# A change to a kernel

A Trainium2 kernel in Tile for eight cores. Each change is traced through the code before it is run; then its result is given, and at the end why.

## The inputs

From the reference program:

~~~python
kernel_name = 'mk_cond_resid_d2_seqx_r2_f8fc12'
~~~

The reference program's inputs, by name, type and shape, before any split over the cores:

~~~text
x: bfloat16 [4, 1024, 512]
cond_2048: bfloat16 [4, 1024]
L0_cond_W_in: bfloat16 [2048, 512]
L0_cond_W_conv: bfloat16 [1024, 1, 4]
L0_cond_b_conv: bfloat16 [1024]
L0_cond_ln_g: bfloat16 [1024]
L0_cond_ln_b: bfloat16 [1024]
L0_cond_W_xproj: bfloat16 [48, 1024]
L0_cond_W_dt: bfloat16 [16, 16]
L0_cond_b_dt: bfloat16 [16]
L0_cond_A_log: bfloat16 [16]
L0_cond_D: bfloat16 [1024]
L0_cond_W_out: bfloat16 [512, 1024]
L1_cond_q_weight: bfloat16 [512, 512]
L1_cond_k_weight: bfloat16 [512, 512]
L1_cond_v_weight: bfloat16 [512, 512]
L1_cond_w_weight: bfloat16 [512, 512]
L1_cond_u_weight: bfloat16 [512, 512]
~~~

## The kernel

This version passes the check below.

~~~python
from concourse import mybir, bass
from concourse.libnrt import PhysicalAddress
from concourse.kernels.custom_comms.subchip_allgather import plan
from concourse.kernels.custom_comms.operand import DstId, remote_transfer
dt = mybir.dt
A = mybir.AluOpType
AF = mybir.ActivationFunctionType
BF, FH, F32 = dt.bfloat16, dt.float16, dt.float32
NCH = 8
def input_shard_spec():
    ba = ("core_a", "core_b")
    return {
        "x": (ba, None, None),
        "cond_2048": (ba, None),
        "L0_cond_W_conv": ("hbm", None, None),
        "L0_cond_b_conv": ("hbm",),
        "L0_cond_ln_g": ("hbm",),
        "L0_cond_ln_b": ("hbm",),
        "L0_cond_D": ("hbm",),
        "L0_cond_W_xproj": (None, "hbm"),
    }
def pair_send(tc, cc, sem, out, src):
    for arm in tc.SwitchCoreId([mybir.EngineType.Pool], n=128):
        me = plan(2, arm.node_id_4 & 1)[arm.pa.phys]
        (w,) = [w for w in me.writes if w.dst != me.phys]
        pa = PhysicalAddress.from_phys(w.dst)
        cc.remote_dma_fused([
            remote_transfer(
                dst_ids=[DstId(rid=pa.rid, pnc=pa.pnc)],
                dma_engine_mask=w.engines,
                remote_sem=sem.sem,
                src=src(me.rank),
                dst=out,
            )
        ])
def kernel(tc, ins, outs):
    nc = tc.nc
    V, S, G, T, Y = nc.vector, nc.scalar, nc.gpsimd, nc.tensor, nc.sync
    x, cond = ins["x"], ins["cond_2048"]
    W_in = ins["L0_cond_W_in"]
    pid = nc.partition_id()
    par = pid % 2
    sc_dram = nc.dram_tensor("cp_scratch", [NCH, 1, 16, 128], FH)
    import contextlib
    with contextlib.ExitStack() as st:
        ec = st.enter_context
        cst = ec(tc.sbuf_pool(name="cst", bufs=1))
        natp = ec(tc.sbuf_pool(name="natp", bufs=3))
        wk2 = ec(tc.sbuf_pool(name="wk2", bufs=2))
        wk3 = ec(tc.sbuf_pool(name="wk3", bufs=3))
        psv = ec(tc.psum_pool(name="psv", bufs=3))
        psm = ec(tc.psum_pool(name="psm", bufs=2))
        est_r = [cst.tile([128, 206 if j == 0 else 106], F32, name=f"est_r{j}") for j in range(4)]
        yx = [cst.tile([128, 4, 128], BF, name=f"yx{c}") for c in range(4)]
        gath = [nc.dram_tensor(f"gath{j}", [8, 128, 512], BF) if j < 2 else cst.tile([128, 8, 512], BF, name=f"gath{j}") for j in range(4)]
        kvx = [cst.tile([128, 2, 512], BF, name=f"kvx{c}") for c in range(4)]
        shared = [t[:] for t in est_r] + [t[:] for t in yx] + [t[:] for t in kvx] + [g[:] for g in gath]
        cc = ec(tc.collective(replica_groups=[list(range(8))], shared_outs=shared, sems=17))
        sem_st, sem_y, sem_kv, sem_o = (cc.sems[4 * i:4 * i + 4] for i in range(4))
        mode = {"tail": True}
        def mm_ps(name="mm", dtype=F32, n=512):
            if mode["tail"]:
                return psv.tile([128, 2 * n], dtype, tag="pv", name=name)
            return psm.tile([128, n], dtype, tag="mm", name=name)
        idf = cst.tile([128, 128], F32, name="idf")
        idb = cst.tile([128, 128], BF, name="idb")
        tri = cst.tile([128, 128], BF, name="tri")
        onesb = cst.tile([128, 128], BF, name="onesb")
        G.memset(idf[:], 1.0)
        G.affine_select(out=idf[:], in_=idf[:], compare_op=A.is_equal, fill=0.0, base=0, pattern=[[-1, 128]], channel_multiplier=1)
        V.tensor_copy(idb[:], idf[:])
        G.memset(onesb[:], 1.0)
        G.affine_select(out=tri[:], in_=onesb[:], compare_op=A.is_ge, fill=0.0, base=0, pattern=[[1, 128]], channel_multiplier=-1)
        idh = cst.tile([128, 128], FH, name="idh")
        V.tensor_copy(idh[:], idf[:])
        zer = cst.tile([64, 128], F32, name="zer")
        V.memset(zer[:], 0.0)
        lneg = cst.tile([128, 128], FH, name="lneg")
        lpos = cst.tile([128, 128], FH, name="lpos")
        V.memset(lneg[:], -1.0)
        V.memset(lpos[:], 2.0)
        phalf = cst.tile([128, 32], F32, name="phalf")
        nhalf = cst.tile([128, 32], F32, name="nhalf")
        V.memset(phalf[:], 0.5)
        V.memset(nhalf[:], -0.5)
        x_sb = [wk2.tile([128, 2, 512], BF, tag="x_sb", name="x_sb")]
        xo = [cst.tile([128, 512], BF, name=f"xo{j}") for j in range(4)]
        xv = x[0].rearrange("(j c p) f -> j p c f", p=128, c=2)
        Y.dma_start(out=x_sb[0][:], in_=xv[0])
        win_nat = []
        def load_win(q):
            n = natp.tile([128, 4, 512], BF, tag="nat", name="win_nat")
            Y.dma_start(out=n[:], in_=W_in[bass.ds(q * 1024 + par * 512, 512), :].rearrange("(m p) k -> p m k", p=128))
            win_nat.append(n)
        load_win(0)
        wu = wk2.tile([128, 512], BF, tag="Tc", name="wu")
        V.memset(wu[:], 1.0)
        ps = psv.tile([128, 1024], F32, tag="pv", name="warm")
        for i in range(14):
            T.matmul(ps[:, (i % 2) * 512:(i % 2) * 512 + 512], wu[:, 0:128], wu[:], start=True, stop=True)
        rows = cst.tile([24, 128], BF, name="rows")
        Y.dma_start(out=rows[0:4, :], in_=cond[0, bass.ds(par * 512, 512)].rearrange("(m p) -> m p", p=128))
        Y.dma_start(out=rows[4:8, :], in_=ins["L0_cond_b_conv"].rearrange("(m p) -> m p", p=128))
        Y.dma_start(out=rows[8:12, :], in_=ins["L0_cond_ln_g"].rearrange("(m p) -> m p", p=128))
        Y.dma_start(out=rows[12:16, :], in_=ins["L0_cond_ln_b"].rearrange("(m p) -> m p", p=128))
        Y.dma_start(out=rows[16:20, :], in_=cond[0, 512:1024].rearrange("(m p) -> m p", p=128))
        Y.dma_start(out=rows[20:24, :], in_=cond[0, 0:512].rearrange("(m p) -> m p", p=128))
        wcv_b = cst.tile([128, 4, 4], BF, name="wcv_b")
        Y.dma_start(out=wcv_b[:], in_=ins["L0_cond_W_conv"].rearrange("(m p) o j -> p m (o j)", p=128))
        wx_nat = wk2.tile([48, 512], BF, tag="yo", name="wx_nat")
        Y.dma_start(out=wx_nat[:], in_=ins["L0_cond_W_xproj"][:, :])
        wxd_nat = wk2.tile([16, 512], BF, tag="yo", name="wxd_nat")
        Y.dma_start(out=wxd_nat[:], in_=ins["L0_cond_W_xproj"][32:48, :])
        wdt_nat = cst.tile([16, 16], BF, name="wdt_nat")
        Y.dma_start(out=wdt_nat[:], in_=ins["L0_cond_W_dt"][:, :])
        load_win(1)
        gbb = wk2.tile([64, 512], BF, tag="dw", name="gbb")
        V.memset(gbb[:], 0.0)
        D_bc = cst.tile([128, 512], BF, name="D_bc")
        for r in range(2):
            Y.dma_start(out=gbb[32 * r:32 * r + 1, :], in_=ins["L0_cond_ln_g"][:].unsqueeze(0))
            Y.dma_start(out=gbb[32 * r + 1:32 * r + 2, :], in_=ins["L0_cond_ln_b"][:].unsqueeze(0))
        al_bc = cst.tile([128, 16], BF, name="al_bc")
        bdt_bc = cst.tile([128, 16], BF, name="bdt_bc")
        Y.dma_start(out=al_bc[:], in_=ins["L0_cond_A_log"][:].partition_broadcast(128))
        Y.dma_start(out=bdt_bc[:], in_=ins["L0_cond_b_dt"][:].partition_broadcast(128))
        x_sb.append(wk2.tile([128, 2, 512], BF, tag="x_sb", name="x_sb"))
        Y.dma_start(out=x_sb[1][:], in_=xv[1])
        Y.dma_start(out=D_bc[:], in_=ins["L0_cond_D"][:].partition_broadcast(128))
        s_bc = cst.tile([128, 1, 512], BF, name="s_bc")
        Y.dma_start(out=s_bc[:, 0], in_=cond[0, 0:512].partition_broadcast(128))
        ps = mm_ps("cols_ps", BF, 1024)
        T.transpose(ps[:, 0:24], rows[:], idb[0:24, 0:24])
        cols = cst.tile([128, 24], F32, name="cols")
        V.tensor_copy(cols[:], ps[:, 0:24])
        te, bc, gc, bcol, s2c, s1c = (cols[:, 4 * i:4 * i + 4] for i in range(6))
        s1sq, s2sq = cst.tile([128, 4], BF, name="s1sq"), cst.tile([128, 4], BF, name="s2sq")
        V.tensor_tensor(s1sq[:], s1c, s1c, A.mult)
        V.tensor_tensor(s2sq[:], s2c, s2c, A.mult)
        wcv = cst.tile([128, 4, 4], F32, name="wcv")
        V.tensor_copy(wcv[:], wcv_b[:])
        diag = cst.tile([128, 4, 4, 128], BF, name="diag")
        for m in range(4):
            for j in range(4):
                G.tensor_scalar(diag[:, m, j], idb[:], wcv[:, m, j:j + 1], None, A.mult)
        dg = cst.tile([128, 4, 128], BF, name="dg")
        for m in range(4):
            V.tensor_scalar(dg[:, m], idb[:], gc[:, m:m + 1], None, A.mult)
        gb = cst.tile([64, 512], FH, name="gb")
        V.tensor_copy(gb[:], gbb[:])
        onesf = cst.tile([64, 128], F32, name="onesf")
        V.memset(onesf[:], 1.0)
        winT = cst.tile([128, 4, 1024], BF, tag="winT", name="winT")
        def win_transpose(q):
            for h in range(2):
                ps = mm_ps("wT", BF, 1024)
                for k in range(2 * h, 2 * h + 2):
                    for m in range(4):
                        T.transpose(ps[:, (k % 2) * 512 + m * 128:(k % 2) * 512 + m * 128 + 128], win_nat[q][:, m, k * 128:k * 128 + 128], idb[:])
                (V.tensor_copy if h else S.copy)(winT[:, 2 * h:2 * h + 2, q * 512:q * 512 + 512], ps[:, 0:1024].rearrange("p (k o) -> p k o", k=2))
        win_transpose(0)
        wdtT_ps = mm_ps("wdtT", BF, 1024)
        T.transpose(wdtT_ps[0:16, 0:16], wdt_nat[:], idb[0:16, 0:16])
        wdtT = cst.tile([16, 16], BF, name="wdtT")
        V.tensor_copy(wdtT[:], wdtT_ps[0:16, 0:16])
        wxT = cst.tile([128, 4, 48], F32, name="wxT")
        ps = mm_ps("wxT_ps", BF, 1024)
        for m in range(4):
            T.transpose(ps[:, m * 32:m * 32 + 32], wx_nat[0:32, m * 128:m * 128 + 128], idb[0:32, 0:32])
        V.tensor_copy(wxT[:, :, 0:32], ps[:, 0:128].rearrange("p (m j) -> p m j", m=4))
        ps = mm_ps("wxd_ps")
        for m in range(4):
            T.matmul(ps[:, m * 16:m * 16 + 16], wxd_nat[:, m * 128:m * 128 + 128], wdtT[:], start=True, stop=True)
        V.tensor_copy(wxT[:, :, 32:48], ps[:, 0:64].rearrange("p (m j) -> p m j", m=4))
        WW = cst.tile([128, 4, 100], BF, name="WW")
        Wsq = cst.tile([128, 4, 2], BF, name="Wsq")
        V.memset(Wsq[:], 1.0)
        V.memset(WW[:], 1.0)
        for m in range(4):
            g1, b1 = gc[:, m:m + 1], bcol[:, m:m + 1]
            V.tensor_scalar(WW[:, m, 0:48], wxT[:, m], g1, None, A.mult)
            V.tensor_scalar(WW[:, m, 51:99], wxT[:, m], b1, None, A.mult)
            V.tensor_scalar(WW[:, m, 49:50], g1, g1, None, A.mult)
            V.tensor_scalar(WW[:, m, 50:51], g1, b1, None, A.mult)
            V.tensor_scalar(WW[:, m, 99:100], b1, b1, None, A.mult)
            V.tensor_scalar(Wsq[:, m, 1:2], g1, g1, None, A.mult)
        est0 = cst.tile([128, 206], F32, name="est0")
        ps = mm_ps("csum")
        for m in range(4):
            T.matmul(ps[:, 0:100], onesb[:], WW[:, m], start=(m == 0), stop=(m == 3))
        V.tensor_copy(est0[:, 106:206], ps[:, 0:100])
        Anc = cst.tile([128, 16], F32, name="Anc")
        cs = cst.tile([128, 100], F32, name="cs")
        xr_prev = [None]
        chunk = [dict() for _ in range(NCH)]
        blk = [dict() for _ in range(4)]
        def stage_a(j):
            B = blk[j]
            if j > 1:
                x_sb.append(wk2.tile([128, 2, 512], BF, tag="x_sb", name="x_sb"))
                Y.dma_start(out=x_sb[j][:], in_=xv[j])
                yield
            xT = cst.tile([128, 4, 256], BF, tag="xT", name="xT")
            ps = mm_ps("xT_ps", BF, 1024)
            for k in range(4):
                for c in range(2):
                    T.transpose(ps[:, k * 256 + c * 128:k * 256 + c * 128 + 128], x_sb[j][:, c, k * 128:k * 128 + 128], idb[:])
            S.copy(xT[:], ps[:, 0:1024].rearrange("p (k t) -> p k t", k=4))
            xr = wk2.tile([128, 4, 259], BF, tag="xr", name="xr")
            if j == 0:
                V.memset(xr[:, :, 0:3], 0.0)
            else:
                G.tensor_copy(xr[:, :, 0:3], xr_prev[0][:, :, 256:259])
            xr_prev[0] = xr
            yield
            for m in range(4):
                ps = mm_ps("xr_ps")
                for k in range(4):
                    T.matmul(ps[:, 0:256], winT[:, k, m * 128:m * 128 + 128], xT[:, k], start=(k == 0), stop=(k == 3))
                S.activation(xr[:, m, 3:259], ps[:, 0:256], AF.Identity, bias=te[:, m:m + 1])
                yield
            xc = wk2.tile([128, 4, 256], BF, tag="xc", name="xc")
            for m in range(4):
                ps = mm_ps("cv_ps")
                for jj in range(4):
                    T.matmul(ps[:, 0:256], diag[:, m, jj], xr[:, m, jj:jj + 256], start=(jj == 0), stop=(jj == 3))
                S.activation(xc[:, m], ps[:, 0:256], AF.Silu, bias=bc[:, m:m + 1])
                yield
            B["xc"] = xc
            sq = cst.tile([128, 4, 256], BF, tag="sq", name="sq")
            S.activation(sq[:], xc[:], AF.Square)
            yield
            es = est0 if j == 0 else wk2.tile([128, 106], F32, tag="est", name="est")
            for c in range(2):
                ps = mm_ps("st_ps")
                for m in range(4):
                    T.matmul(ps[:, 0:51], xc[:, m, c * 128:c * 128 + 128], WW[:, m, 0:51], start=(m == 0), stop=(m == 3))
                for m in range(4):
                    T.matmul(ps[:, 51:53], sq[:, m, c * 128:c * 128 + 128], Wsq[:, m], start=(m == 0), stop=(m == 3))
                S.copy(es[:, c * 53:c * 53 + 53], ps[:, 0:53])
                yield
            B["es"] = es
            pair_send(tc, cc, sem_st[j], est_r[j][:], lambda r: es[:])
            yield
            if j == 0:
                win_transpose(1)
            sg = wk3.tile([128, 4, 256], BF, tag="sg", name="sg")
            for m in range(4):
                if m == 1:
                    cc.wait_inc(sem_st[j], 8, acquire=[est_r[j][:]])
                ps = mm_ps("g_ps")
                for k in range(4):
                    T.matmul(ps[:, 0:256], winT[:, k, 512 + m * 128:512 + m * 128 + 128], xT[:, k], start=(k == 0), stop=(k == 3))
                S.activation(sg[:, m], ps[:, 0:256], AF.Silu)
                yield
            B["sg"] = sg
        def stage_a2(j):
            B = blk[j]
            er = est_r[j]
            if j == 0:
                G.tensor_tensor(cs[:], er[:, 106:206], B["es"][:, 106:206], A.add)
                G.tensor_tensor(cs[:, 83:99], cs[:, 83:99], bdt_bc[:], A.add)
                S.activation(Anc[:], al_bc[:], AF.Tanh)
                G.tensor_scalar(Anc[:], Anc[:], -0.01, None, A.mult)
            E = V if j == 0 else G
            stt = wk2.tile([128, 2, 53], F32, tag="stt", name="stt")
            E.tensor_tensor(stt[:].rearrange("p c k -> p (c k)"), er[:, 0:106], B["es"][:, 0:106], A.add)
            w = wk2.tile([128, 12, 2], F32, tag="stw", name="stw")
            mu, var, rstd, n2, t1, t2, nm = (w[:, i] for i in range(7))
            pre = wk2.tile([128, 4, 2, 32], F32, tag="pre", name="pre")
            G.memset(pre[:], 1.0)
            E.tensor_scalar(mu, stt[:, :, 48], 1.0 / 1024, None, A.mult)
            E.tensor_tensor(t1, mu, mu, A.mult)
            E.tensor_scalar(var, stt[:, :, 51], 1.0 / 1024, 1e-5, A.mult, A.add)
            E.tensor_tensor(var, var, t1, A.subtract)
            E.tensor_scalar(var, var, 1e-5, None, A.max)
            G.tensor_tensor(rstd, var, nhalf[:, 0:2], A.pow)
            E.tensor_tensor(pre[:, 3, :, 1], var, rstd, A.mult)
            E.tensor_scalar(pre[:, 3, :, 0], mu, -1.0, None, A.mult)
            yield
            E.tensor_scalar(t2, t1, cs[:, 49:50], None, A.mult)
            E.tensor_tensor(t2, t2, stt[:, :, 52], A.add)
            E.tensor_tensor(t1, mu, stt[:, :, 49], A.mult)
            E.tensor_scalar(t1, t1, -2.0, None, A.mult)
            E.tensor_tensor(t2, t2, t1, A.add)
            E.tensor_tensor(t2, t2, rstd, A.mult)
            E.tensor_scalar(t1, mu, cs[:, 50:51], None, A.mult)
            E.tensor_tensor(t1, stt[:, :, 50], t1, A.subtract)
            E.tensor_scalar(t1, t1, 2.0, None, A.mult)
            E.tensor_tensor(t2, t2, t1, A.add)
            E.tensor_tensor(t2, t2, rstd, A.mult)
            E.tensor_scalar(t2, t2, cs[:, 99:100], None, A.add)
            E.tensor_scalar(t2, t2, 0.0, 1.0, A.max, A.min)
            G.tensor_tensor(nm, t2, phalf[:, 0:2], A.pow)
            yield
            for c in range(2):
                p0 = pre[:, 0:3, c, 0:16]
                cs3 = cs[:, 0:48].rearrange("p (i d) -> p i d", i=3)
                cb3 = cs[:, 51:99].rearrange("p (i d) -> p i d", i=3)
                E.tensor_scalar(p0, cs3, mu[:, c:c + 1], None, A.mult)
                E.tensor_tensor(p0, stt[:, c, 0:48].rearrange("p (i d) -> p i d", i=3), p0, A.subtract)
                E.tensor_scalar(p0, p0, rstd[:, c:c + 1], None, A.mult)
                E.tensor_tensor(p0, p0, cb3, A.add)
                E.tensor_scalar(pre[:, 0, c, 0:16], pre[:, 0, c, 0:16], nm[:, c:c + 1], None, A.mult)
            yield
            yield
            S.activation(pre[:, 2], pre[:, 2], AF.Tanh)
            for c in range(2):
                E.tensor_tensor(pre[:, 2, c, 0:16], pre[:, 2, c, 0:16], Anc[:], A.mult)
            E.tensor_scalar(pre[:, 2], pre[:, 2], 1.0, None, A.add)
            yield
            yield
            ps = mm_ps("prT_ps")
            for i in range(4):
                T.transpose(ps[0:64, i * 128:i * 128 + 128], pre[:, i].rearrange("p c d -> p (c d)"), idf[:])
            rw = wk2.tile([48, 128], FH, tag="rw", name="rw")
            bca = wk2.tile([48, 3, 128], F32, tag="bca", name="bca")
            S.copy(bca[:], ps[0:48, 0:384].rearrange("p (i t) -> p i t", i=3))
            S.copy(rw[:], ps[0:48, 384:512])
            bT, cT, aT = (bca[:, i] for i in range(3))
            yield
            Pp = wk2.tile([48, 128], F32, tag="Pp", name="Pp")
            rP = wk2.tile([48, 128], F32, tag="rP", name="rP")
            V.tensor_tensor_scan(Pp[:], aT, zer[0:48, :], 1.0, A.mult, A.add)
            V.reciprocal(rP[:], Pp[:])
            bdP = wk2.tile([48, 128], F32, tag="bdP", name="bdP")
            V.tensor_tensor(bdP[:], bT, rP[:], A.mult)
            pk = wk2.tile([48, 2, 128], FH, tag="pk", name="pk")
            V.tensor_scalar(pk[:, 0], rP[:], 10.0, None, A.mult)
            V.tensor_tensor(pk[:, 1], cT, Pp[:], A.mult)
            bdb = wk2.tile([48, 128], FH, tag="bdb", name="bdb")
            G.tensor_copy(bdb[:], bdP[:])
            for c in range(2):
                Y.dma_start(out=sc_dram[2 * j + c, 0], in_=pk[32 * c:32 * c + 16, 1])
            pe = wk2.tile([48, 48], F32, tag="pe", name="pe")
            G.tensor_scalar(pe[:], idf[0:48, 0:48], Pp[:, 127:128], None, A.mult)
            yield
            ps2 = mm_ps("bd_ps")
            T.transpose(ps2[:, 0:48], bdP[:], idf[0:48, 0:48])
            T.matmul(ps2[:, 64:112], onesf[0:48, :], pe[:], start=True, stop=True)
            nbd = wk2.tile([128, 48], F32, tag="nbd", name="nbd")
            S.mul(nbd[:], ps2[:, 0:48], -1.0)
            Pe = wk2.tile([128, 48], F32, tag="Pe", name="Pe")
            S.copy(Pe[:], ps2[:, 64:112])
            for c in range(2):
                C = chunk[2 * j + c]
                C["Pe"], C["nbd"] = Pe[:, 32 * c:32 * c + 16], nbd[:, 32 * c:32 * c + 16]
                C["lim"] = pk[32 * c:32 * c + 16, 0]
                C["bdb"], C["cP"], C["rw"], C["rstd"] = bdb[32 * c:32 * c + 16], pk[32 * c:32 * c + 16, 1], rw[32 * c:32 * c + 2], rstd[:, c:c + 1]
            yield
        def stage_a3(ci):
            C, c = chunk[ci], ci % 2
            xc = blk[ci // 2]["xc"]
            LR = wk2.tile([128, 512], FH, tag="LR", name="LR")
            for q in range(4):
                Y.dma_start(out=LR[32 * q:32 * q + 1, :].rearrange("o (d t) -> o d t", d=4), in_=C["lim"][4 * q:4 * q + 4])
            C["LR"] = LR
            Tc = wk2.tile([128, 16, 128], FH, tag="Tc", name="Tc")
            for h in range(2):
                E = V if ci == 0 and h else G
                E.tensor_tensor(Tc[:, h * 8:h * 8 + 8], tri[:].unsqueeze(1).to_broadcast([128, 8, 128]), C["nbd"][:, h * 8:h * 8 + 8].unsqueeze(2).to_broadcast([128, 8, 128]), A.mult)
            C["T"] = Tc
            yield
            ps = mm_ps("xn_ps")
            for m in range(4):
                T.matmul(ps[:, m * 128:m * 128 + 128], xc[:, m, c * 128:c * 128 + 128], dg[:, m], start=(m == 0), stop=False, skip_group_check=True)
            T.matmul(ps[:, 0:512], C["rw"], gb[32 * c:32 * c + 2, :], start=False, stop=True, skip_group_check=True)
            xn = wk3.tile([128, 512], FH, tag="xn", name="xn")
            S.activation(xn[:], ps[:, 0:512], AF.Copy, scale=C["rstd"])
            C["xn"] = xn
            yield
            ps2 = mm_ps("M_ps")
            T.matmul(ps2[:, 0:128], C["bdb"], C["cP"], start=True, stop=True)
            MT = wk3.tile([128, 128], FH, tag="MT", name="MT")
            S.copy(MT[:], ps2[:, 0:128])
            G.tensor_tensor(MT[:], MT[:], tri[:], A.mult)
            C["MT"] = MT
            xnD = wk2.tile([128, 512], FH, tag="xnD", name="xnD")
            G.tensor_tensor(xnD[:], xn[:], D_bc[:], A.mult)
            C["xnD"] = xnD
            yield
            Cb = wk2.tile([128, 16, 128], FH, tag="Cb", name="Cb")
            Y.dma_start(out=Cb[:], in_=sc_dram[ci, 0].partition_broadcast(128))
            C["Cb"] = Cb
            yield
        qs = [cst.tile([128, 2, 16], F32, name=f"qs{g}") for g in range(2)]
        for g in range(2):
            V.memset(qs[g][:], 10.0)
        U = [dict() for _ in range(64)]
        grp = [dict() for _ in range(16)]
        def unit(u):
            return u // 8, (u // 4) % 2, (u // 2) % 2, u % 2
        def scan_prep(u):
            ci, g, hh, dh = unit(u)
            C, R = chunk[ci], grp[u // 4]
            if u % 4 == 0:
                R["lo"] = wk2.tile([128, 2, 16, 128], FH, tag="lo", name="lo")
                R["kk"] = wk2.tile([128, 2, 16, 128], FH, tag="kk", name="kk")
            ht = g * 2 + hh
            ps = psv.tile([128, 1024], F32, tag="pv", name="pv")
            for q in range(2):
                d0 = dh * 8 + q * 4
                T.matmul(ps[:, q * 512:q * 512 + 512], C["xn"][:, ht * 128:ht * 128 + 128], C["T"][:, d0:d0 + 4], start=True, stop=False)
            U[u]["ps"] = ps
        def scan_lo(u):
            ci, g, hh, dh = unit(u)
            C, R, ps = chunk[ci], grp[u // 4], U[u]["ps"]
            for q in range(2):
                r = 32 * (dh * 2 + q)
                T.matmul(ps[:, q * 512:q * 512 + 512], lneg[r:r + 1, :], C["LR"][r:r + 1, :], start=False, stop=True, tile_position=(r, 0))
        def scan_evac(u):
            ci, g, hh, dh = unit(u)
            R, ps = grp[u // 4], U[u]["ps"]
            S.copy(R["lo"][:, hh, dh * 8:dh * 8 + 8], ps[:].rearrange("p (d t) -> p d t", d=8))
        def scan_hi(u):
            ci, g, hh, dh = unit(u)
            ps = U[u]["ps"]
            for q in range(2):
                r = 32 * (dh * 2 + q)
                T.matmul(ps[:, q * 512:q * 512 + 512], lpos[r:r + 1, :], chunk[ci]["LR"][r:r + 1, :], start=False, stop=True, skip_group_check=True, tile_position=(r, 0))
        def scan_e(u):
            ci, g, hh, dh = unit(u)
            e = grp[u // 4]["lo"][:, hh, dh * 8:dh * 8 + 8, 0]
            V.scalar_tensor_tensor(e, qs[g][:, hh, dh * 8:dh * 8 + 8], -10.0, e, A.add, A.max)
        def scan_h0(u):
            ci, g, hh, dh = unit(u)
            e = grp[u // 4]["lo"][:, hh, dh * 8:dh * 8 + 8, 0]
            h0 = U[u]["ps"][:].rearrange("p (d t) -> p d t", d=8)[:, :, 0]
            V.tensor_tensor(h0, e, h0, A.min)
        def scan_run(u):
            ci, g, hh, dh = unit(u)
            R = grp[u // 4]
            V.tensor_tensor_scan(R["kk"][:, hh, dh * 8:dh * 8 + 8].rearrange("p d t -> p (d t)"), R["lo"][:, hh, dh * 8:dh * 8 + 8].rearrange("p d t -> p (d t)"), U[u]["ps"][:], 0.0, A.max, A.min)
        def grp_state(n, hh):
            ci, g = n // 2, n % 2
            R = grp[n]
            E = V if hh else G
            E.tensor_tensor(qs[g][:, hh], R["kk"][:, hh, :, 127], R["lo"][:, hh, :, 127], A.subtract)
            E.tensor_tensor(qs[g][:, hh], qs[g][:, hh], chunk[ci]["Pe"], A.mult)
        def grp_ck(n, hh, E):
            kk = grp[n]["kk"]
            E.tensor_tensor(kk[:, hh], kk[:, hh], chunk[n // 2]["Cb"][:], A.mult)
        def grp_sum(n, half):
            ci, g = n // 2, n % 2
            R, C = grp[n], chunk[ci]
            if half == 0:
                R["y"] = psm.tile([128, 512], F32, tag="mm", name="yps")
            yo = R["y"][:, 0:256].rearrange("p (h t) -> p h t", h=2)
            if half:
                for hh in range(2):
                    hs = slice((g * 2 + hh) * 128, (g * 2 + hh) * 128 + 128)
                    T.matmul(yo[:, hh], C["xn"][:, hs], C["MT"][:], start=False, stop=False, skip_group_check=True)
                    T.matmul(yo[:, hh], C["xnD"][:, hs], idh[:], start=False, stop=False, skip_group_check=True)
            for d in range(half * 8, half * 8 + 8):
                T.matmul(yo, idh[:], R["kk"][:, :, d], start=(d == 0), stop=(d == 15), skip_group_check=True)
            if half:
                if n % 4 == 0:
                    pair[n // 4]["yg"] = wk2.tile([128, 2, 4, 128], BF, tag="yg", name="yg")
                R["ys"] = wk2.tile([128, 2, 128], FH, tag="ys", name="ys")
                if n < 14:
                    S.copy(R["ys"][:], yo)
        def grp_gate(n):
            ci, g = n // 2, n % 2
            if n >= 14:
                S.copy(grp[n]["ys"][:], grp[n]["y"][:, 0:256].rearrange("p (h t) -> p h t", h=2))
            C, tt = chunk[ci], (ci % 2) * 128
            V.tensor_tensor(pair[n // 4]["yg"][:, ci % 2, 2 * g:2 * g + 2], grp[n]["ys"][:], blk[ci // 2]["sg"][:, 2 * g:2 * g + 2, tt:tt + 128], A.mult)
        def y_send(j):
            yg = pair[j]["yg"]
            pair_send(tc, cc, sem_y[j], yx[j][:], lambda r: yg[:, 1 - r])
            yo = wk2.tile([128, 4, 128], BF, tag="yo", name="yo")
            G.tensor_copy(yo[:], yg[:, bass.ds(par, 1)].rearrange("p o m t -> p (o m) t"))
            pair[j]["yo"] = yo
        def y_wait(j):
            cc.wait_inc(sem_y[j], 8, acquire=[yx[j][:]])
        woT = cst.tile([128, 8, 512], BF, name="woT")
        WT = {}
        def transpose_w(dst, nat, n, E):
            for k in range(n):
                ps = mm_ps("wT", BF, 1024)
                for m in range(4):
                    T.transpose(ps[:, m * 128:m * 128 + 128], nat[:, m, k * 128:k * 128 + 128], idb[:])
                (V.tensor_copy if k % 2 and E is V else S.copy)(dst[:, k], ps[:, 0:512])
                yield
        def wo_weights():
            W_out = ins["L0_cond_W_out"]
            for hf in range(2):
                n = natp.tile([128, 4, 512], BF, tag="nat", name="wo_nat")
                Y.dma_start(out=n[:], in_=W_out[:, bass.ds(par * 512 if hf == 0 else 512 - par * 512, 512)].rearrange("(m p) k -> p m k", p=128))
                yield from transpose_w(woT[:, hf * 4:hf * 4 + 4], n, 4, V)
        ss = cst.tile([128, 5, 4], F32, name="ss")
        dc = cst.tile([128, 5, 4], F32, name="dc")
        def load_w(nm):
            n = natp.tile([128, 4, 512], BF, tag="nat", name=f"nat_{nm}")
            Y.dma_start(out=n[:], in_=ins[f"L1_cond_{nm}_weight"].rearrange("(m p) k -> p m k", p=128))
            return n
        def demod(nm, i, ws, sq):
            ps = mm_ps("ss_ps")
            for o in range(4):
                for k in range(4):
                    T.matmul(ps[:, o:o + 1], ws[:, k, o * 128:o * 128 + 128], sq[:, k:k + 1], start=(k == 0), stop=(k == 3))
            S.copy(ss[:, i], ps[:, 0:4])
            yield
            yield
            G.tensor_scalar(ss[:, i], ss[:, i], 1e-8, None, A.add)
            G.tensor_tensor(dc[:, i], ss[:, i], nhalf[:, 0:4], A.pow)
            if nm == "q":
                G.tensor_tensor(dc[:, i], dc[:, i], dc[:, 0], A.mult)
                G.tensor_scalar(dc[:, i], dc[:, i], 32.0 ** -0.5, None, A.mult)
            if nm == "v":
                G.tensor_tensor(dc[:, i], dc[:, i], s2c, A.mult)
        def kqv_weights():
            for nm in "kvq":
                i = "kquvw".index(nm)
                n = load_w(nm)
                yield
                WT[nm] = cst.tile([128, 4, 512], BF, name=f"W{nm}T")[:]
                yield from transpose_w(WT[nm], n, 4, S)
                ws = natp.tile([128, 4, 512], BF, tag="nat", name="ws")
                for h in range(2):
                    S.activation(ws[:, 2 * h:2 * h + 2], WT[nm][:, 2 * h:2 * h + 2], AF.Square)
                    yield
                yield from demod(nm, i, ws, s1sq)
                yield
        def late_weights():
            late = cst.tile([128, 2, 4, 512], BF, tag="winT", name="late")
            WT["w"], WT["vu"] = late[:, 0], late[:, 1]
            for nm in "wu":
                i = "kquvw".index(nm)
                n = load_w(nm)
                yield
                ws = natp.tile([128, 4, 512], BF, tag="nat", name="ws")
                for k in range(4):
                    ps = mm_ps("wT", BF, 1024)
                    for m in range(4):
                        T.transpose(ps[:, m * 128:m * 128 + 128], n[:, m, k * 128:k * 128 + 128], idb[:])
                    S.activation(ws[:, k], ps[:, 0:512], AF.Square)
                    yield
                yield from demod(nm, i, ws, s2sq)
                dw = wk2.tile([128, 4, 128], FH, tag="dw", name="dw")
                for m in range(4):
                    G.tensor_scalar(dw[:, m], idh[:], dc[:, i, m:m + 1], None, A.mult)
                yield
                yield
                dst = WT["w"] if nm == "w" else natp.tile([128, 4, 512], BF, tag="nat", name="WuT")[:]
                for k in range(4):
                    ps = mm_ps("wsT")
                    for m in range(4):
                        T.matmul(ps[:, m * 128:m * 128 + 128], n[:, m, k * 128:k * 128 + 128], dw[:, m], start=True, stop=True)
                    if nm == "w":
                        S.copy(dst[:, k], ps[:, 0:512])
                    else:
                        S.mul(dst[:, k], ps[:, 0:512], dc[:, 3, k:k + 1])
                    yield
            n = load_w("v")
            yield
            yield
            for ik in range(4):
                ps = mm_ps("wvu")
                for om in range(4):
                    T.matmul(ps[:, 0:512], n[:, om, ik * 128:ik * 128 + 128], dst[:, om], start=(om == 0), stop=(om == 3))
                S.copy(WT["vu"][:, ik], ps[:, 0:512])
                yield
        pair = [dict() for _ in range(4)]
        kvs = [cst.tile([128, 2, 512], BF, name=f"kvs{j}") for j in range(4)]
        QT = cst.tile([128, 4, 512], BF, name="QT")
        xq = cst.tile([128, 4, 4, 128], BF, name="xq")
        def stage_c(j):
            xs = xo[j][:]
            late = j == 3
            Y.dma_start(out=xs, in_=x[0, bass.ds(j * 256 + par * 128, 128), :])
            yield
            ps = mm_ps("op")[:, 0:512]
            T.matmul(ps, idb[:], xs, start=True, stop=False)
            for k in range(8):
                if k == 4 and j == 3:
                    yield
                T.matmul(ps, (pair[j]["yo"] if k < 4 else yx[j])[:, k % 4], woT[:, k], start=False, stop=(k == 7))
            if late:
                yield
            S.copy(xs, ps)
            yield
            x1s = wk2.tile([128, 512], BF, tag="ob", name="x1s")
            V.tensor_tensor(x1s[:], xs, s_bc[:, 0], A.mult)
            bs = wk2.tile([128, 6], F32, tag="bs", name="bs")
            ba = wk2.tile([128, 4], F32, tag="ba", name="ba")
            V.bn_stats(bs[:], x1s[:])
            V.bn_aggr(ba[:, 0:2], bs[:])
            yield
            G.tensor_scalar(ba[:, 2:3], ba[:, 1:2], 1e-5, None, A.add)
            G.tensor_tensor(ba[:, 2:3], ba[:, 2:3], nhalf[:, 0:1], A.pow)
            yield
            V.tensor_scalar(x1s[:], x1s[:], ba[:, 0:1], ba[:, 2:3], A.subtract, A.mult)
            if not late:
                yield
            ps = mm_ps("xh_ps", BF, 1024)
            for k in range(4):
                T.transpose(ps[:, k * 128:k * 128 + 128], x1s[:, k * 128:k * 128 + 128], idb[:])
            if late:
                yield
            S.copy(xq[:, j], ps[:, 0:512].rearrange("p (k t) -> p k t", k=4))
            if not late:
                yield
            ps = mm_ps("k_ps")[:, 0:512]
            for o in range(4):
                for k in range(4):
                    T.matmul(ps[:, o * 128:o * 128 + 128], WT["k"][:, k, o * 128:o * 128 + 128], xq[:, j, k], start=(k == 0), stop=(k == 3))
            if late:
                yield
            S.copy(kvs[j][:, 0], ps)
            if not late:
                yield
            ps = mm_ps("v_ps")[:, 0:512]
            for k in range(4):
                T.matmul(ps, xq[:, j, k], WT["v"][:, k], start=(k == 0), stop=(k == 3))
            if late:
                yield
            S.copy(kvs[j][:, 1], ps)
            if not late:
                yield
            pair_send(tc, cc, sem_kv[j], kvx[j][:], lambda r: kvs[j][:])
            ps = mm_ps("q_ps")[:, 0:512]
            for o in range(4):
                for k in range(4):
                    T.matmul(ps[:, o * 128:o * 128 + 128], WT["q"][:, k, o * 128:o * 128 + 128], xq[:, j, k], start=(k == 0), stop=(k == 3))
            if late:
                yield
            for o in range(4):
                S.mul(QT[:, o, j * 128:j * 128 + 128], ps[:, o * 128:o * 128 + 128], dc[:, 1, o:o + 1])
            yield
            cc.wait_inc(sem_kv[j], 8, acquire=[kvx[j][:]])
            yield
        at = [None]
        acc = {}
        tiles = [t for j in range(4) for t in (kvs[j], kvx[j])]
        WARM = 0
        def keep_warm(ps, n):
            if n:
                T.matmul(ps[:, 0:n], onesb[:], woT[:, 0, 0:n], start=True, stop=True)
        def ex_tile(i):
            return wk2.tile([128, 1024], BF, tag="kk" if i % 2 else "lo", name="ex")
        def unit_at(g, hp, kts, q0, nq, cell, init, then):
            st_ = {}
            def sc():
                st_["ps"] = ps = psv.tile([128, 1024], F32, tag="pv", name="sc")
                keep_warm(ps, WARM)
                for i, kt in enumerate(kts):
                    for q in range(0, nq, 128):
                        o = 2 * (i * nq + q)
                        T.matmul(ps[:, o:o + 256].rearrange("p (h q) -> p h q", h=2), tiles[kt][:, 0, g * 128:g * 128 + 128], qm[(q0 + q) // 128][hp][:, :, g * 128:g * 128 + 128], start=True, stop=True)
            def ex():
                st_["ex"] = e = ex_tile(hp)
                S.activation(e[:], st_["ps"][:], AF.Exp)
            def weighted(what):
                for i, kt in enumerate(kts):
                    for hh in range(2):
                        h = hp * 2 + hh
                        e = st_["ex"][:, 2 * i * nq:2 * (i + 1) * nq].rearrange("p (b h q) -> p b h q", h=2, q=128)[:, :, hh]
                        lhs = tiles[kt][:, 1, g * 128 + 32 * h:g * 128 + 32 * h + 32] if what == 0 else onesb[:, 0:32]
                        c0 = what * 256 + cell
                        T.matmul(st_["set"][32 * h:32 * h + 32, c0:c0 + nq].rearrange("p (b q) -> p b q", q=128), lhs, e, start=False, stop=False, tile_position=(0, 32 * h), skip_group_check=True)
            def av():
                if init:
                    acc["set"] = sets.pop(0)
                st_["set"] = acc["set"]
                weighted(0)
            def den():
                weighted(1)
                if then:
                    then(st_["set"])
            return sc, ex, av, den, init
        qm = [None] * 4
        def mask_q(j):
            pool, tag = ((wk2, "xc"), (wk2, "xr"), (wk2, "x_sb"), (wk3, "sg"))[j]
            qm[j] = [pool.tile([128, 2, 512], BF, tag=tag, name="qm") for _ in range(2)]
            for h in range(4):
                V.tensor_scalar(qm[j][h // 2][:, h % 2].rearrange("p (g q) -> p g q", g=4), QT[:, :, j * 128:j * 128 + 128], hm[:, h:h + 1], None, A.mult)
        sets, made = [], [0]
        def next_set():
            if made[0] < 12:
                made[0] += 1
                sets.append(psm.tile([128, 512], F32, tag="mm", name="set"))
                V.memset(sets[-1][:], 0.0)
        def keep(g, ps):
            acc[g] = t = wk2.tile([128, 512], F32, tag="Cb" if g % 2 else "Tc", name="acc")
            V.tensor_copy(t[:], ps[:])
            next_set()
        def norm_rows(g, ps):
            t = acc[g]
            V.tensor_tensor(t[:], t[:], ps[:], A.add)
            next_set()
        held = []
        def norm_finish(g):
            t = acc[g]
            V.reciprocal(t[:, 256:512], t[:, 256:512])
            V.scalar_tensor_tensor(at[0][:, g, 0:256], t[:, 0:256], dc[:, 3, g:g + 1], t[:, 256:512], A.mult, A.mult)
            replace(g, 0, 256)
        def norm_two(j, g0, ps):
            t = wk2.tile([128, 512], F32, tag="Tc", name="acc2")
            V.tensor_copy(t[:], ps[:])
            next_set()
            r = t[:, 256:512]
            V.reciprocal(r, r)
            for i in range(2):
                g, c = g0 + i, slice(i * 128, i * 128 + 128)
                V.scalar_tensor_tensor(at[0][:, g, j * 128:j * 128 + 128], t[:, c], dc[:, 3, g:g + 1], r[:, c], A.mult, A.mult)
                replace(g, j * 128, j * 128 + 128)
        def norm_one(j, g, ps):
            r = wk2.tile([128, 512], F32, tag="Tc", name="rec")
            c = g % 2 * 128
            V.reciprocal(r[:, 0:128], ps[:, 256 + c:384 + c])
            V.scalar_tensor_tensor(at[0][:, g, j * 128:j * 128 + 128], ps[:, c:c + 128], dc[:, 3, g:g + 1], r[:, 0:128], A.mult, A.mult)
            replace(g, j * 128, j * 128 + 128)
        blk32 = cst.tile([128, 4, 8], BF, name="blk32")
        G.memset(blk32[:], 1.0)
        G.affine_select(out=blk32[:], in_=blk32[:], compare_op=A.is_ge, fill=0.0, base=0, pattern=[[-32, 4], [0, 8]], channel_multiplier=1)
        G.affine_select(out=blk32[:], in_=blk32[:], compare_op=A.is_ge, fill=0.0, base=31, pattern=[[32, 4], [0, 8]], channel_multiplier=-1)
        hm = cst.tile([128, 4], F32, name="hm")
        G.tensor_copy(hm[:], blk32[:, :, 0])
        LIMIT = 75.0
        guard = {}
        def score_bound():
            mx = cst.tile([128, 3], F32, name="mx")
            mask_q(3)
            yield
            src = ([t[:, 0] for t in kvs], [t[:, 0] for t in kvx], [QT[:, g] for g in range(4)])
            for i, four in enumerate(src):
                sqt = natp.tile([128, 4, 512], BF, tag="nat", name="sqt")
                for k in range(4):
                    V.tensor_tensor(sqt[:, k], four[k], four[k], A.mult)
                yield
                ps = mm_ps("nrm")
                for k in range(4):
                    if i < 2:
                        rhs = sqt[:, k]
                    else:
                        rhs = sqt[:, k]
                    T.matmul(ps[32 * k:32 * k + 32, 0:512], blk32[:].rearrange("p a b -> p (a b)"), rhs, start=True, stop=True, tile_position=(0, 32 * k))
                V.tensor_reduce(mx[:, i:i + 1], ps[:, 0:512], mybir.AxisListType.X, A.max)
                yield
            V.tensor_tensor(mx[:, 0:1], mx[:, 0:1], mx[:, 1:2], A.max)
            yield
            ps = mm_ps("nrmT")
            T.transpose(ps[0:1, 0:128], mx[:, 0:1], idf[:])
            T.transpose(ps[0:1, 128:256], mx[:, 2:3], idf[:])
            two = cst.tile([1, 4], F32, name="two")
            V.tensor_reduce(two[:, 0:2], ps[0:1, 0:256].rearrange("p (a b) -> p a b", a=2), mybir.AxisListType.X, A.max)
            V.tensor_tensor(two[:, 2:3], two[:, 0:1], two[:, 1:2], A.mult)
            V.tensor_scalar(two[:, 3:4], two[:, 2:3], LIMIT * LIMIT, None, A.is_gt)
            fi = cst.tile([1, 1], dt.int32, name="fi")
            V.tensor_copy(fi[:], two[:, 3:4])
            guard["fi"] = fi
            yield
            ps = mm_ps("flag")
            T.matmul(ps[:, 0:1], onesf[0:1, :], two[:, 3:4], start=True, stop=True)
            mask = cst.tile([128, 256], dt.uint8, name="mask")
            V.tensor_copy(mask[:], ps[:, 0:1].to_broadcast([128, 256]))
            guard["mask"] = mask
            yield
        def slow_attention(fb):
            kvg = natp.tile([128, 2, 1024], BF, tag="nat", name="kvg")
            qc = wk2.tile([128, 128], BF, tag="ob", name="qc")
            dcg = wk2.tile([128, 4], F32, tag="bs", name="dcg")
            with tc.For_i(0, 4, 1) as g:
                V.tensor_copy(dcg[:, 0:1], dc[:, 3, bass.ds(g, 1)])
                for kt in range(8):
                    V.tensor_copy(kvg[:, :, kt * 128:kt * 128 + 128], tiles[kt][:, :, bass.ds(g * 128, 128)])
                with tc.For_i(0, 512, 128) as q0:
                    V.tensor_copy(qc[:], QT[:, bass.ds(g, 1), bass.ds(q0, 128)].rearrange("p a b -> p (a b)"))
                    ab = wk2.tile([128, 128], BF, tag="ys", name="ab")
                    for h in range(4):
                        hs = slice(32 * h, 32 * h + 32)
                        ps = psv.tile([128, 1024], F32, tag="pv", name="ssc")
                        for k in range(0, 1024, 512):
                            T.matmul(ps[:, k:k + 512], qc[hs], kvg[hs, 0, k:k + 512], start=True, stop=True, tile_position=(32 * h, 0))
                        sm = wk2.tile([128, 4], F32, tag="ba", name="sm")
                        V.tensor_reduce(sm[:, 0:1], ps[:], mybir.AxisListType.X, A.max)
                        V.tensor_scalar(sm[:, 1:2], sm[:, 0:1], -1.0, None, A.mult)
                        e = ex_tile(0)
                        S.activation(e[:], ps[:], AF.Exp, bias=sm[:, 1:2], accum_out=sm[:, 2:3])
                        pt = psv.tile([128, 2048], BF, tag="pv", name="pt")
                        for kt in range(8):
                            T.transpose(pt[:, kt * 128:kt * 128 + 128], e[:, kt * 128:kt * 128 + 128], idb[:])
                        eT = ex_tile(1)
                        S.copy(eT[:], pt[:, 0:1024])
                        po = psv.tile([128, 1024], F32, tag="pv", name="spo")
                        for kt in range(8):
                            T.matmul(po[:, 0:32], eT[:, kt * 128:kt * 128 + 128], kvg[:, 1, kt * 128 + 32 * h:kt * 128 + 32 * h + 32], start=(kt == 0), stop=(kt == 7))
                        V.reciprocal(sm[:, 3:4], sm[:, 2:3])
                        V.tensor_scalar(ab[:, hs], po[:, 0:32], sm[:, 3:4], None, A.mult)
                    pt = psv.tile([128, 2048], BF, tag="pv", name="spt")
                    T.transpose(pt[:, 0:128], ab[:], idb[:])
                    S.mul(fb[:, bass.ds(g, 1), bass.ds(q0, 128)].rearrange("p a b -> p (a b)"), pt[:, 0:128], dcg[:, 0:1])
        def replace(g, q0, q1):
            V.copy_predicated(at[0][:, g, q0:q1], guard["mask"][:, 0:q1 - q0], guard["fb"][:, g, q0:q1])
        def run_units(units, between=lambda i: None):
            n = len(units)
            for i in range(-2, n + 1):
                if i + 2 < n:
                    units[i + 2][0]()
                if 0 <= i < n:
                    units[i][1]()
                if i >= 1:
                    if i >= 2 and units[i - 1][4]:
                        units[i - 2][3]()
                    units[i - 1][2]()
                    if i >= 2 and not units[i - 1][4]:
                        units[i - 2][3]()
                    between(i - 1)
            units[n - 1][3]()
        ov = outs[0][:, :, :].rearrange("b (j p t) f -> j b p t f", j=4, p=2)
        def final(j):
            ps = mm_ps("fin")[:, 0:512]
            for k in range(4):
                T.matmul(ps, xq[:, j, k], WT["vu"][:, k], start=(k == 0), stop=False)
            for g in range(4):
                T.matmul(ps, at[0][:, g, j * 128:j * 128 + 128], WT["w"][:, g], start=False, stop=(g == 3))
            ob = wk2.tile([128, 512], BF, tag="ob", name="ob")
            if j == 3:
                halves = gath[j][:].rearrange("p r f -> p (r f)").rearrange("p (h r f) -> h p r f", h=2, r=8)
                for h in range(2):
                    c = slice(256 * h, 256 * h + 256)
                    V.tensor_tensor(ob[:, c], ps[:, c], xo[j][:, c], A.add)
                    cc.remote_dma_broadcast_einops(halves[h], ob[:, c], remote_sem=(sem_o[j], cc.sems[16])[h], repeat="R p f -> S p R f")
                for h in range(2):
                    c = slice(256 * h, 256 * h + 256)
                    cc.wait_inc((sem_o[j], cc.sems[16])[h], 16, acquire=[halves[h]])
                    for b in range(4):
                        (Y if b < 2 else S).dma_start(out=ov[j, b].rearrange("p t f -> t p f")[:, :, c], in_=halves[h][:, 2 * b:2 * b + 2])
                return
            V.tensor_tensor(ob[:], ps, xo[j][:], A.add)
            cc.remote_dma_broadcast_einops(gath[j][:], ob[:], remote_sem=sem_o[j], repeat="R p f -> S R p f" if j < 2 else "R p f -> S p R f")
            cc.wait_inc(sem_o[j], 16, acquire=[gath[j][:]])
            for b in range(4):
                if j < 2:
                    Y.dma_start(out=ov[j, b], in_=gath[j][2 * b:2 * b + 2])
                else:
                    Y.dma_start(out=ov[j, b].rearrange("p t f -> t p f"), in_=gath[j][:, 2 * b:2 * b + 2])
        def run(gen):
            for _ in gen:
                pass
        run(stage_a(0))
        run(stage_a2(0))
        run(stage_a3(0))
        run(stage_a(1))
        run(wo_weights())
        mode["tail"] = False
        def chain(*gens):
            for g in gens:
                yield from g
        jobs = []
        for j in range(4):
            jobs.append([16 * j + (22 if j < 3 else 19), 1, chain(stage_c(j), score_bound()) if j == 3 else stage_c(j)])
        for j in range(1, 4):
            if j > 1:
                jobs.append([16 * (j - 2), 1, stage_a(j)])
            jobs.append([16 * (j - 1), 1, stage_a2(j)])
        for ci in range(1, NCH):
            jobs.append([8 * (ci - 1) + 1 if ci % 2 else 8 * (ci - 1) + 2, 1, stage_a3(ci)])
        jobs.append([0, 2, kqv_weights()])
        jobs.insert(0, [30, 1, late_weights()])
        EN = mybir.EngineType
        def slot(s):
            if s + 2 < 64:
                scan_prep(s + 2)
                scan_lo(s + 2)
            if 0 <= s + 1 < 64:
                scan_hi(s + 1)
            if s + 2 < 64:
                scan_evac(s + 2)
            if 0 <= s + 1 < 64:
                scan_e(s + 1)
            if 0 <= s < 64:
                scan_run(s)
            if 0 <= s + 1 < 64:
                scan_h0(s + 1)
            for n in range(16):
                sl = 4 * n + 3
                if s == sl - 1 and n < 14:
                    grp_state(n, 0)
                    grp_ck(n, 0, G)
                if s == sl and n >= 14:
                    grp_ck(n, 0, V)
                if s == sl + 1 and n < 14:
                    grp_state(n, 1)
                if s == sl + (1 if n == 15 else 2):
                    grp_ck(n, 1, V)
                if s == sl + (2 if n == 15 else 3):
                    grp_sum(n, 0)
                if s == sl + (3 if n == 15 else 4):
                    grp_sum(n, 1)
                if s == sl + (4 if n == 15 else 5):
                    grp_gate(n)
                if n % 4 == 3 and s == sl + (5 if n == 15 else 6):
                    y_send(n // 4)
                if n % 4 == 3 and s == sl + (6 if n == 15 else 7):
                    y_wait(n // 4)
            for job in jobs:
                if s >= job[0] and job[2] is not None:
                    for _ in range(job[1] if s % 2 else 1):
                        if next(job[2], 1) == 1:
                            job[2] = None
                            break
        with tc.manual_schedule(engines={EN.PE, EN.Activation, EN.DVE, EN.Pool}):
            for s in range(-2, 64):
                slot(s)
                if s in (57, 61):
                    mask_q((s - 57) // 4)
            mode["tail"] = True
            tail = [63]
            def between(i):
                tail[0] += 1
                slot(tail[0])
                if i == 4:
                    next_set()
                if i == 8:
                    mask_q(2)
                if i == 12:
                    guard["fb"] = natp.tile([128, 4, 512], BF, tag="nat", name="fb")
                    V.memset(guard["fb"][:], 0.0)
                    at[0] = natp.tile([128, 4, 512], BF, tag="nat", name="at")
            next_set()
            units = []
            for g in range(4):
                for kp in range(3):
                    for hp in range(2):
                        end = kp == 2 and hp == 1
                        units.append(unit_at(g, hp, (2 * kp, 2 * kp + 1), 0, 256, 0, kp == 0 and hp == 0, (lambda ps, g=g: keep(g, ps)) if end else None))
            for g in range(4):
                for hp in range(2):
                    units.append(unit_at(g, hp, (6, 7), 0, 256, 0, hp == 0, (lambda ps, g=g: norm_rows(g, ps) if g < 2 else held.append((g, ps))) if hp == 1 else None))
            run_units(units, between)
            for job in jobs:
                if job[2] is not None:
                    run(job[2])
            unsafe = nc.values_load(guard["fi"][0:1, 0:1], min_val=0, max_val=1)
            with tc.If(unsafe == 1):
                slow_attention(guard["fb"])
            for g, ps in held:
                norm_rows(g, ps)
            for g in range(4):
                norm_finish(g)
            units = []
            for j in (2, 3):
                for g in range(4):
                    for kq in range(2):
                        for hp in range(2):
                            last = j == 3 and g > 1
                            end = (g % 2 or last) and kq == 1 and hp == 1
                            units.append(unit_at(g, hp, tuple(range(4 * kq, 4 * kq + 4)), j * 128, 128, (g % 2) * 128, g % 2 == 0 and kq == 0 and hp == 0, (lambda ps, j=j, g=g, last=last: norm_one(j, g, ps) if last else norm_two(j, g - 1, ps)) if end else None))
            def after(i):
                if i in (10, 12, 23):
                    final({10: 0, 12: 1, 23: 2}[i])
            run_units(units, after)
            final(3)
~~~

## The check

Each version is built for the chip and then run in the instruction-level simulator with its race detector on. The run must end, and the outputs must be finite and agree with the reference within bounds. A version can fail by a data race, a semaphore race, a deadlock, NaN or inf, wrong values, a read of memory that it has not written, or a refusal by the build. The simulator fills memory that was never written with NaN and refuses most reads of bytes that still belong to an earlier tile. Tile gives a tile its slot at its first write; tiles of one tag take their slots in the order in which the code first writes them, while other ready work may be reordered; a deadlock over slots is found when the kernel is built.

## Change 1, to the kernel above

~~~diff
--- before.py
+++ after.py
@@ -850,7 +850,7 @@
                 yield from g
         jobs = []
         for j in range(4):
-            jobs.append([16 * j + (22 if j < 3 else 19), 1, chain(stage_c(j), score_bound()) if j == 3 else stage_c(j)])
+            jobs.append([16 * j + (24, 24, 22, 19)[j], 1, chain(stage_c(j), score_bound()) if j == 3 else stage_c(j)])
         for j in range(1, 4):
             if j > 1:
                 jobs.append([16 * (j - 2), 1, stage_a(j)])
~~~

### Trace

1. The diff has one hunk. In the `jobs` list, the start slot of `stage_c(j)` changes from `16 * j + (22 if j < 3 else 19)` to `16 * j + (24, 24, 22, 19)[j]`. The starts go from 22, 38, 54, 67 to 24, 40, 54, 67, so only j = 0 and j = 1 move, two slots later. Touched through their bodies are `xo`, `pair[j]["yo"]`, `yx`, the tags "mm", "ob", "bs", "ba", and also `xq`, `kvs`, `kvx`, `QT`, `sem_kv[0]` and `sem_kv[1]`. The tuple has four entries for j in 0..3, so the index is in range.

2. Trips of `stage_c(0)`, with rate 1 and one `next` per slot:
   - 24: load of `xs`
   - 25: `op`, then `S.copy(xs, ps)`
   - 26: `bn_stats`
   - 27: the `pow` step
   - 28: normalise
   - 29: `xh_ps` into `xq`
   - 30: `k_ps`
   - 31: `v_ps`
   - 32: `pair_send` and `q_ps`
   - 33: `cc.wait_inc(sem_kv[j], 8, ...)`
   - 34: exhausted

   `stage_c(1)` runs the same steps at 40 to 50. `stage_c(2)` stays at 54 to 64.

3. Are the inputs ready? For `y_send(0)`, n = 3 and sl = 15, so it is issued at s = 21, and `y_wait(0)` at s = 22. `op` reads `yo` and `yx[0]` at 25, formerly 23. For j = 1, sl = 31: send 37, wait 38, read 41. Each read stays after its wait in program order. `WT["k"]`, `WT["v"]`, `WT["q"]` and `dc[:, 1]` come from `kqv_weights`, which starts at 0 and whose place is unchanged. The stage asks for them at 30, 31 and 32 instead of 28, 29 and 30, so no name is requested earlier than before.

4. Are the outputs still early enough? `mask_q(0)` runs after slot 57 and reads `QT[:, :, 0:128]`, written at 32. `mask_q(1)` runs after slot 61 and reads columns written at 48. Score units read `kvs` and `kvx` only from `run_units`, after slot 63; the kv waits stand at 33 and 49. `final(0)` and `final(1)` read `xo` and `xq` later still. These margins remain.

5. Can the "mm" tag (`psm`, `bufs=2`) now close a slot cycle under the manual order? `grp_sum(n, 0)` first writes `y` at 4n+6, and for n < 14 `S.copy(R["ys"][:], yo)` reads it last at 4n+7, so it spans the jobs of slot 4n+6. At s = 30 (n = 6), `y` holds one slot while `stage_c(0)` takes `k_ps`. Its `S.copy(kvs[j][:, 0], ps)` precedes the yield, because `late` is false. At s = 42 (n = 9), the stage only does `bn_stats`. At s = 46 (n = 10), `k_ps` is again written and copied in the one step.
   Other jobs in these slots (`stage_a`, `stage_a2`, `stage_a3`, weights) likewise copy their PSUM tile out before yielding. The peak in program order is therefore `y` plus one tile, which is two. A new tile needs a release whose reader stands earlier in the emitted order, so no later reader is awaited.

6. The SBUF tags: "ob" in `wk2` has two slots. `x1s(0)` lives 26 to 29, `x1s(1)` 42 to 45, `x1s(2)` from 56. "bs" and "ba" have the same spacing. For "yo", `yo(0)` is last read at 25; `yo(2)` is written by `y_send(2)` at sl = 47, s = 53. `yo(1)` is read at 41, and `yo(3)` at 68 or so (sl = 63, n = 15, +5) follows it. No reuse is overtaken.

7. Does the changed order against other exchanges hurt? `stage_a(3)` starts at 16, sends on `sem_st[3]` at its fourteenth step, s = 29, and waits at the sixteenth, s = 31. The kv send moves from 30 to 32 and its wait from 31 to 33, so the `sem_st[3]` wait now comes before the kv send. Both cores of a pair run the same slot list, and each sends on `sem_st[3]` before waiting on it; the same holds for `sem_kv[0]`. No core waits for a send that its peer has placed behind that same wait. For j = 1, send 48 and wait 49 lie between `y_wait(1)` at 38 and `y_send(2)` at 53.

8. Semaphore values: `sem_kv[0]` and `sem_kv[1]` are separate entries of `cc.sems`, each used by one send and one wait for 8. No increment meant for `sem_st` or `sem_y` can satisfy them. `kvx[j]` has no writer other than the peer's transfer, so an early peer write hits no live local data.

9. `late_weights` begins at 30 and stands first in `jobs`. It shares with `stage_c` "mm" and the `dc` tile. Its columns of `dc` come from indices 3 and 4, whereas `stage_c` reads column 1, and Tile orders any overlap it tracks.

10. Weighing: no fault appeared. The riskiest shift is the kv exchange passing behind the `sem_st[3]` wait, closed by the send at 29 that precedes the wait at 31 on every core. The forecast is that this version passes.

Verdict before the run: it passes the check (chance of passing: 93 in 100).

### Result

The version passed the check.

## Why change 1 passed

A near version failed with a data race:

~~~text
concourse.bass_interp.WorkerRaceCondition: Worker process crashed during simulation: 3 (exit code 1), 4 (exit code 1), 5 (exit code 1), 7 (exit code 1), 8 (exit code 1)
Worker 8 raised bass_rust.RaceCondition: Multi-core race on kvx2_131: prior op issued by core 6, current op issued by core 7 (detected on core 7)
READ(kvx2_131) without proper synchronization with prior op WRITE(kvx2_131) that updates collective_10_88 to 8, but this READ only waited on collective_10_88 >= 0.
[cut]
~~~

From that version to this one:

~~~diff
--- before.py
+++ after.py
@@ -851,5 +851,5 @@
         jobs = []
         for j in range(4):
-            jobs.append([16 * j + (24 if j < 3 else 19), 1, chain(stage_c(j), score_bound()) if j == 3 else stage_c(j)])
+            jobs.append([16 * j + (24, 24, 22, 19)[j], 1, chain(stage_c(j), score_bound()) if j == 3 else stage_c(j)])
         for j in range(1, 4):
             if j > 1:
~~~

The moved stages could fail as the near version did only if a score unit read `kvx[j]` before `cc.wait_inc(sem_kv[j], 8, acquire=[kvx[j][:]])` was issued. That call executes nothing; of the accesses of `kvx[j]` on this core it makes only the later ones wait for the count, so its place in program order decides.

It is the tenth step of `stage_c`. Starts 24, 40 and 54 put it in slots 33, 49 and 63. Units are traced only after slot 63, so all three waits come first. `stage_c(3)` is unmoved.

The near version started j = 2 at 16 * 2 + 24 = 56. Its send then fell in slot 64 and its wait in slot 65, inside `run_units`. `between` runs slot 64 at the end of i = 1 and slot 65 at the end of i = 2. But `units[i + 2][0]()` at i = 2 traces unit 4 (g = 0, kp = 2, hp = 0), which reads tiles 4 and 5; `tiles[5]` is `kvx[2]`. That read came before the wait, and the message says so: a READ of `kvx2_131` that "only waited on collective_10_88 >= 0" while the peer's WRITE raises it to 8. The message names no instruction, but unit 4's score matmuls are the only reads of `kvx[2]` traced before that wait.

The entry 22 for j = 2 keeps the wait in slot 63. The rule comes from the settled `wait_inc` semantics and the message.

On a chip. No chip run of this version is shown, and a pass in the simulator leaves that open.

The trace in hindsight. The forecast was right. Steps 2 and 4 decided it: the waits at 33 and 49, `stage_c(2)` left at 54 to 64, and score units read only after slot 63.

Step 9 is false in "Its columns of `dc` come from indices 3 and 4": `"kquvw".index(nm)` gives 4 for "w" and 2 for "u", and index 3 belongs to "v", which `late_weights` only reads, in `dc[:, 3, k:k + 1]`. Column 1 for "q" stays separate, so its conclusion stands.

Step 10 named the `sem_st[3]` order as the riskiest shift, but here a `wait_inc` holds no engine; the tight margin was the kv wait against the first score reads. The pass settles the slot and exchange doubts of steps 5 to 7 for this check.

To carry over. When a change delays a job that ends in `cc.wait_inc`, count its steps to the slot where the wait is issued and compare that with the first trace-order read of the acquired buffer; here one slot past the limit turned a pass into a race.
